# A change to a kernel

A Trainium2 kernel in raw Bass. Each change is traced through the code before it is run; then its result is given, and at the end why.

## The inputs

From the reference program:

~~~python
kernel_name = 'mk_adj_ffn_d1_adj_r2_12a894'
_drawn_inputs = setup_inputs
def setup_inputs(seed: int=0):
    np.random.seed(seed)
    _w = jnp.asarray
    def _rec_inputs():
        import jax
        import jax.numpy as jnp
        _gk = jax.random.key(seed)
        x = -0.0005207 + 1.001 * jax.random.normal(jax.random.fold_in(_gk, 1), (4096, 128), jnp.float32)
        _a = jax.random.bernoulli(jax.random.fold_in(_gk, 2), 0.00195312, (4096, 4096))
        _af = _a.astype(jnp.float32)
        adj = _af
        return (x, adj)
    x, adj = _rec_inputs()
    def _L0_gnn_setup():
        import jax, jax.numpy as jnp
        import numpy as np
        N, M, D = (4096, 4096, 128)
        GAMMA = 0.1
        NEG = -9000000000000000.0
        XAVIER_GAIN = 1.414
        key = jax.random.key(seed)
        k1, k2, k3, k4, k5 = jax.random.split(key, 5)
        input1 = jax.random.normal(k1, (N, D), dtype=jnp.float32)
        input2 = jax.random.normal(k2, (M, D), dtype=jnp.float32)
        adj = (jax.random.uniform(k3, (N, M)) < 0.004).astype(jnp.float32)
        std = XAVIER_GAIN * float(np.sqrt(2.0 / (D + 1)))
        a1 = jax.random.normal(k4, (D, 1), dtype=jnp.float32) * std
        a2 = jax.random.normal(k5, (D, 1), dtype=jnp.float32) * std
        return {'input1': input1, 'input2': input2, 'adj': adj, 'a1': a1, 'a2': a2}
    _L0_gnn_all = _L0_gnn_setup()
    _L0_gnn_in = {k: v for k, v in _L0_gnn_all.items() if k in ('input2', 'a1', 'a2')}
    del _L0_gnn_all
    def _L0_ffn_setup():
        import jax, jax.numpy as jnp
        import numpy as np
        IN_CH = 128
        OUT_CH = 128
        key = jax.random.key(seed)
        kx, kw, kb = jax.random.split(key, 3)
        x = jax.random.normal(kx, (8, 2048, IN_CH), dtype=jnp.float32)
        bound = 1.0 / np.sqrt(IN_CH)
        weight = jax.random.uniform(kw, (OUT_CH, IN_CH), dtype=jnp.float32, minval=-bound, maxval=bound)
        bias = jax.random.uniform(kb, (OUT_CH,), dtype=jnp.float32, minval=-bound, maxval=bound)
        return {'x': x, 'weight': weight, 'bias': bias}
    _L0_ffn_all = _L0_ffn_setup()
    _L0_ffn_in = {k: v for k, v in _L0_ffn_all.items() if k in ('weight', 'bias')}
    del _L0_ffn_all
    return {'x': x, 'adj': adj, 'L0_gnn_input2': _L0_gnn_in['input2'], 'L0_gnn_a1': _L0_gnn_in['a1'], 'L0_gnn_a2': _L0_gnn_in['a2'], 'L0_ffn_weight': _L0_ffn_in['weight'], 'L0_ffn_bias': _L0_ffn_in['bias']}
def setup_inputs(seed=0):
    import zlib
    import numpy as np
    out = dict(_drawn_inputs(seed))
    spreads = {}
    factors = {'L0_ffn_bias': 3.466}
    for name, (base, spread) in spreads.items():
        noise = np.random.default_rng([zlib.crc32(name.encode()), seed]).standard_normal(out[name].shape)
        drawn = base * np.exp(spread * noise) if base else spread * noise
        out[name] = jnp.asarray(drawn.astype(out[name].dtype))
    for name, factor in factors.items():
        out[name] = (out[name] * factor).astype(out[name].dtype)
    return out
~~~

## The kernel

This version passes the check below. Parts that the changes do not touch are left out, as marked.

~~~python
from contextlib import ExitStack
from math import log
import concourse.bass as bass
from concourse import mybir
ALU = mybir.AluOpType
ACT = mybir.ActivationFunctionType
AX = mybir.AxisListType
F32 = mybir.dt.float32
F16 = mybir.dt.float16
I32 = mybir.dt.int32
BF16 = mybir.dt.bfloat16
P = 128
N, M, D = 4096, 4096, 128
TILES = 2
CHUNK = TILES * P
CHUNKS = N // CHUNK
# ... lines 17 to 23 stand in the diff
GAMMA = 0.1
WSCALE = 4096.0
LOSCALE = 2048.0
STEEP = -1e30
# ... lines 28 to 31 left out
RANGE_AT = CHUNKS - 2
# ... lines 33 to 36 left out
def gnn_ffn(nc, x, adj, in2, a1, a2, w_t, bias, s1_rows, out):
    with ExitStack() as ctx:
        def sb(name, shape, dt):
            return ctx.enter_context(nc.sbuf_tensor(name, shape, dt))
        def ps(name, shape, dt):
# ... lines 42 to 52 stand in the diff
            "p (t d) -> p t d", d=D)
        scratch = minus[1][:, :, :].rearrange("p a b -> p (a b)").bitcast(F32)
        val = [scratch[:, b * QJ * D:(b + 1) * QJ * D].rearrange("p (t d) -> p t d", d=D)
               for b in range(4)]
        val_u, val_v = val[0:2], val[2:4]
        late = sb("late", [P, 5, TILES * D], F32)
        xn = late[:, 0, :].rearrange("p (t d) -> p t d", d=D)
        xn_t = late[:, 1, :]
        x1_bias = late[:, 2, :].rearrange("p (t d) -> p t d", d=D)
# ... lines 62 to 76 stand in the diff
        g_col = sb("g_col", [P, 1], F32)
        bd_arg = sb("bd_arg", [P, 2, JT], F32)
        bd = sb("bd", [P, 2, JT], F32)
        d_lifted = sb("d_lifted", [P, JT], F32)
        b_lifted = sb("b_lifted", [P, JT], F32)
        b_rest = sb("b_rest", [P, JT], F32)
        x_pre = [sb(f"x_pre{b}", [P, TILES, D], F32) for b in range(2)]
        x_res = [sb(f"x_res{b}", [P, TILES, D], F32) for b in range(2)]
        pre_st = sb("pre_st", [P, TILES, 6], F32)
        pre_mv = sb("pre_mv", [P, TILES, 2], F32)
# ... lines 87 to 92 left out
        ac = [sb(f"ac{b}", [P, 3, TILES], F32) for b in range(2)]
        s1_bc = [sb(f"s1_bc{b}", [P, CHUNK], F32) for b in range(2)]
# ... lines 95 to 103 stand in the diff
        post_var = sb("post_var", [P, TILES], F32)
        post_rstd = sb("post_rstd", [P, TILES], F32)
        in2_top = sb("in2_top", [P, QUARTERS], F32)
        range_col = sb("range_col", [P, 8], F32)
        outside = sb("outside", [1, 1], I32)
        acc_y = [ps(f"acc_y{t}", [P, 512], F32) for t in range(TILES)]
        acc_u = [ps(f"acc_u{t}", [P, 512], F32) for t in range(TILES)]
        acc_v = [ps(f"acc_v{t}", [P, 512], F32) for t in range(TILES)]
# ... lines 112 to 122 left out
        halves_m = [as_f32(minus[0]), as_f32(minus[1])]
        gen_mask = [halves_m[q // 2][:, q % 2, :] for q in range(QUARTERS)]
        gen_in2 = weights[0][:, :].bitcast(F32).rearrange(
            "p (t d) -> p t d", d=WC)
        gen_max = weights[2][:, :].bitcast(F32)[:, 0:QUARTERS * CHUNK]
        gen_mcol = post_var
        g_ps = acc_v[1][:, 0:P]
        g_bc_ps = acc_v[1][:, P:P + 1]
        in2_landed = [sem(f"in2_landed{q}") for q in range(QUARTERS)]
# ... lines 132 to 138 stand in the diff
        s1_stored = [sem(f"s1_stored{b}") for b in range(2)]
        s1_spread = sem("s1_spread")
        s1_ready = sem("s1_ready")
# ... lines 142 to 154 left out
        wy_ready = sem("wy_ready")
        s2_ready = sem("s2_ready")
        s2_signs = sem("s2_signs")
# ... lines 158 to 165 left out
        v_val = sem("v_val")
        lifted = sem("lifted")
# ... lines 168 to 170 left out
        u_low = sem("u_low")
        v_low = sem("v_low")
        pre_stats = sem("pre_stats")
        pre_moments = sem("pre_moments")
# ... lines 175 to 181 stand in the diff
        u_done = sem("u_done")
        tile_done = sem("tile_done")
        num_ready = sem("num_ready")
        epi_step = sem("epi_step")
        y_done = sem("y_done")
        lin_step = sem("lin_step")
        y_left = sem("y_left")
        tile_left = sem("tile_left")
# ... lines 190 to 196 left out
        x1b_ready = sem("x1b_ready")
        out_ready = sem("out_ready")
# ... lines 199 to 213 stand in the diff
            return not isinstance(c, int) or c + k < CHUNKS
        def wait_apart(eng, signal, value):
            eng.wait_ge(signal, value)
            eng.sem_inc(waits_apart)
        def range_left(eng):
            eng.wait_ge(outside_ready, 1)
            return eng.value_load(outside[0:1, 0:1], min_val=0, max_val=P)
# ... lines 221 to 248 stand in the diff
            store_s1(1, 1)
            for c in range(CHUNKS):
                b = c % 2
# ... lines 252 to 265 stand in the diff
                if c + 2 < CHUNKS:
                    store_s1(c + 2, b)
            sp.wait_ge(out_ready, CHUNKS - 1)
            sp.dma_start(out[CHUNKS - 2], o_buf[CHUNKS % 2]).then_inc(out_stored[CHUNKS % 2], 16)
            last = (CHUNKS - 1) % 2
            sp.wait_ge(out_ready, CHUNKS)
            sp.dma_start(out[CHUNKS - 1], o_buf[last]).then_inc(out_stored[last], 16)
            count = range_left(sp)
            for b in range(2):
                sp.wait_ge(out_stored[b], 16 * CHUNKS // 2)
            for b in range(2):
                sp.wait_ge(s1_stored[b], 16 * CHUNKS // 2)
            with sp.If(count != 0):
                sp.dma_start(gen_in2[:, :, 0:D], in2.rearrange("p q j d -> p (q j) d")).then_inc(gen_weights, 16)
                with sp.Fori(0, CHUNKS) as n:
                    for q in range(QUARTERS):
                        sp.dma_start(stage[:, q, :], adj[n, q]).then_inc(gen_loaded, 16)
                    sp.dma_start(s1_bc[0][:, :], s1_rows[n].partition_broadcast(P)).then_inc(gen_loaded, 16)
                    sp.dma_start(x_res[0][:, :, :], x[n]).then_inc(gen_loaded, 16)
                    sp.wait_ge(gen_step, GEN * n + GEN)
                    sp.dma_start(out[n], o_buf[0]).then_inc(gen_stored, 16)
                    wait_apart(sp, gen_stored, 16 * n + 16)
        @block.gpsimd
        def _(pool):
            nc.gpsimd.memset(ident[:, :], 0.0).then_inc(ident_zeroed, 1)
            nc.gpsimd.memset(ones[:, :], 1.0)
            nc.gpsimd.memset(neg_half[:, :], -0.5)
# ... lines 293 to 298 stand in the diff
                                        ALU.add).then_inc(pre_pool, 1)
                pool.wait_ge(pre_pool, PRE * n + 1)
# ... lines 301 to 304 left out
                if not isinstance(n, int) or n >= 2:
                    pool.wait_ge(ac_ready, n - 1)
                    pool.wait_ge(s1_spread, n - 1)
                nc.gpsimd.tensor_tensor(pre_s1[b][:, :], pre_dot[b][:, :], pre_rstd[b][:, :],
                                        ALU.mult).then_inc(pre_pool, 1)
            def factors(n, b, first):
# ... lines 311 to 313 left out
                nc.gpsimd.tensor_scalar(pre_h[:, :], pre_s1[b][:, :], g_col[:, 0:1], None,
                                        ALU.add).then_inc(pre_pool, 1)
                wait_apart(pool, pre_pool, PRE * n + 4)
                nc.gpsimd.tensor_scalar(ac_arg[b][:, 0, :], pre_h[:, :], 1.0 - SLOPE, 0.0,
                                        ALU.mult, ALU.min).then_inc(pre_pool, 1)
# ... lines 319 to 337 left out
            def factor_columns():
                pool.wait_ge(bd_ready, 1)
                nc.gpsimd.tensor_scalar(d_lifted[:, :], bd[:, 1, :], WSCALE, 1.0, ALU.mult, ALU.mult)\
                    .then_inc(lifted, 1)
                nc.gpsimd.tensor_scalar(b_lifted[:, :], bd[:, 0, :], WSCALE, 1.0, ALU.mult, ALU.mult)\
                    .then_inc(lifted, 1)
                pool.wait_ge(lifted, 2)
                nc.gpsimd.tensor_copy(w_u[:, :, 0, D], b_lifted[:, :]).then_inc(lifted, 1)
                nc.gpsimd.tensor_copy(w_v[:, :, 0, D], d_lifted[:, :]).then_inc(lifted, 1)
                pool.wait_ge(lifted, 4)
                nc.gpsimd.tensor_tensor(b_rest[:, :], b_lifted[:, :], w_u[:, :, 0, D],
                                        ALU.subtract).then_inc(lifted, 1)
                nc.gpsimd.tensor_tensor(w_v[:, :, 1, D], d_lifted[:, :], w_v[:, :, 0, D],
                                        ALU.subtract).then_inc(factor_cols, 1)
# ... lines 352 to 369 stand in the diff
                    wait_apart(pool, gen_step, GEN * n + 23)
                    nc.gpsimd.tensor_scalar(post_var[:, :], post_mv[:, :, 1], EPS, None,
                                            ALU.add).then_inc(gen_step, 1)
                    pool.wait_ge(gen_step, GEN * n + 24)
                    nc.gpsimd.tensor_tensor(post_rstd[:, :], post_var[:, :], neg_half[:, :],
# ... lines 375 to 393 stand in the diff
            def exps(n, b):
                act.wait_ge(pre_pool, PRE * (n + 1))
                if not isinstance(n, int) or n >= 2:
                    act.wait_ge(tile_left, 2 * n - 2)
                nc.scalar.activation(ac[b][:, :, :], ac_arg[b][:, :, :], ACT.Exp).then_inc(ac_ready, 1)
            def numerator(n, t, b):
                act.wait_ge(u_done, 2 * n + t + 1)
                act.wait_ge(ac_ready, n + 1)
                nc.scalar.activation(num[t][:, :], acc_u[t][:, 0:WC], ACT.Copy,
                                     scale=ac[b][:, 0, t:t + 1]).then_inc(num_ready, 1)
            def copy_spread(n, b):
                act.wait_ge(s1_spread, n + 1)
                if not isinstance(n, int) or n >= 2:
                    act.wait_ge(steep_done, 4 * n - 4)
                    act.wait_ge(plus_ready, 4 * n - 4)
                    act.wait_ge(s1_stored[b], landed(n, b) - 16)
                nc.scalar.activation(s1_bc[b][:, :], spread_ps, ACT.Copy).then_inc(s1_ready, 1)
            def copy_turned(n):
# ... lines 412 to 414 left out
                nc.scalar.activation(xn_t, xnt_ps, ACT.Copy).then_inc(xnt_ready, 1)
            for q in range(QUARTERS):
                act.wait_ge(in2_landed[q], 16)
                nc.scalar.activation(w_y[:, q * QJ:(q + 1) * QJ, 0, 0:D], in2_f[:, q * QJ:(q + 1) * QJ, :],
                                     ACT.Copy, scale=WSCALE).then_inc(wy_high, 1)
            def high_u(q):
                act.wait_ge(u_val, q + 1)
                nc.scalar.activation(w_u[:, q * QJ:(q + 1) * QJ, 0, 0:D], val_u[q % 2], ACT.Copy,
                                     scale=1.0 / LOSCALE).then_inc(u_high, 1)
# ... lines 424 to 476 stand in the diff
                    else:
                        prepare(step)
                    if step == 3 and ahead(c, 1):
                        exps(c + 1, 1 - b)
                if ahead(c, 2):
                    copy_spread(c + 2, b)
                if inner(c):
                    copy_turned(c - 1)
            run_slots(act, slot)
# ... lines 486 to 493 left out
        def _(pe):
# ... lines 495 to 511 left out
            def linear(n):
                pe.wait_ge(xnt_ready, n + 1)
                pe.wait_ge(s1_ready, n + 4 if not isinstance(n, int) else min(n + 4, CHUNKS))
                if inner(n):
                    pe.wait_ge(out_ready, n)
                if isinstance(n, int) and n == RANGE_AT:
                    pe.wait_ge(range_step, 5)
                    nc.tensor.matmul(outside_ps, range_col[:, 6:7], ones[:, 0:1],
                                     start=True, stop=True).then_inc(outside_summed, 1)
                for t in range(TILES):
                    ins = nc.tensor.matmul(ffn_ps[:, cols(t)], xn_t[:, cols(t)], wt_sb[:, :],
                                           start=True, stop=True)
                ins.then_inc(ffn_done, 1)
            def quarter(acc, left, right, t, q):
                for jt in range(q * QJ, (q + 1) * QJ):
                    ins = nc.tensor.matmul(acc[:, 0:2 * WC], left[:, jt, cols(t)],
                                           right[:, jt, :, :].rearrange("p a b -> p (a b)"),
                                           start=(jt == 0), stop=(jt == JT - 1))
                return ins
            def product(acc, left, right, t, ready, c):
                for q in range(QUARTERS):
                    if t == 0:
                        pe.wait_ge(ready, 4 * c + q + 1)
                    ins = quarter(acc, left, right, t, q)
                return ins
            pe.wait_ge(consts_ready, 1)
            spread(0, 0)
            pe.wait_ge(smax_ready, 1)
# ... lines 540 to 600 stand in the diff
                        if t == 1:
                            if ahead(c, 2):
# ... lines 603 to 614 stand in the diff
            with pe.If(range_left(pe) != 0):
                pe.wait_ge(gen_ones, 1)
                with pe.Fori(0, CHUNKS) as n:
# ... lines 618 to 642 left out
        def _(dve):
            def pre_start(n, b):
# ... lines 645 to 647 left out
                for t in range(TILES):
                    nc.vector.bn_stats(pre_st[:, t, :], x_pre[b][:, t, :]).then_inc(pre_stats, 1)
                wait_apart(dve, pre_stats, TILES * (n + 1))
                for t in range(TILES):
                    nc.vector.bn_aggr(pre_mv[:, t, :], pre_st[:, t, :]).then_inc(pre_moments, 1)
                if not inner(n):
                    dve.wait_ge(a1_landed, 16)
# ... lines 655 to 695 stand in the diff
                g = 2 * n + t
                def after(step):
                    dve.wait_ge(epi_step, EPI * g + step)
                dve.wait_ge(num_ready, g + 1)
                nc.vector.scalar_tensor_tensor(out=num2[t][:, :], in0=acc_u[t][:, WC:2 * WC],
                                               scalar=ac[b][:, 1, t:t + 1], in1=num[t][:, :],
                                               op0=ALU.mult, op1=ALU.add).then_inc(epi_step, 1)
                after(1)
                dve.wait_ge(tile_done, g + 1)
                nc.vector.scalar_tensor_tensor(out=num[t][:, :], in0=acc_v[t][:, 0:WC],
                                               scalar=ac[b][:, 2, t:t + 1], in1=num2[t][:, :],
                                               op0=ALU.mult, op1=ALU.add).then_inc(epi_step, 1)
                after(2)
                nc.vector.scalar_tensor_tensor(out=num2[t][:, :], in0=acc_v[t][:, WC:2 * WC],
                                               scalar=ac[b][:, 2, t:t + 1], in1=num[t][:, :],
                                               op0=ALU.mult, op1=ALU.add).then_inc(epi_step, 1)
                after(3)
                nc.vector.tensor_scalar(zc[t][:, 0:1], num2[t][:, D:WC], TINY, None, ALU.max).then_inc(epi_step, 1)
# ... lines 714 to 724 stand in the diff
            def post_start(n):
                if inner(n):
                    wait_apart(dve, post_pool, 2 * n)
                wait_apart(dve, tile_left, 2 * n + 2)
# ... lines 729 to 739 left out
            def finish(n, b):
                dve.wait_ge(ffn_done, n + 1)
                dve.wait_ge(x1b_ready, n + 1)
                if not isinstance(n, int) or n >= 2:
                    dve.wait_ge(out_stored[b], 16 * (n // 2) if isinstance(n, int) else 8 * (n - b))
# ... lines 745 to 749 left out
            def range_check(q):
# ... lines 751 to 764 left out
                nc.vector.tensor_tensor(range_col[:, 7:8], range_col[:, 3:4], range_col[:, 4:5],
                                        ALU.mult).then_inc(range_ops, 1)
                dve.wait_ge(range_ops, 4)
                nc.vector.tensor_tensor(range_col[:, 0:1], range_col[:, 7:8], range_col[:, 5:6],
                                        ALU.mult).then_inc(range_ops, 1)
# ... lines 770 to 772 left out
            nc.vector.memset(w_y[:, :, 0, D:WC], 1.0)
            nc.vector.memset(w_y[:, :, 1, D:WC], 0.0)
            dve.wait_ge(a2_landed, 16)
            for q in range(QUARTERS):
# ... lines 777 to 783 stand in the diff
            ins.then_inc(s2_ready, 1)
            def low_y(q):
                qs = slice(q * QJ, (q + 1) * QJ)
                dve.wait_ge(wy_high, q + 1)
                nc.vector.scalar_tensor_tensor(out=w_y[:, qs, 1, 0:D], in0=in2_f[:, qs, :], scalar=WSCALE,
                                               in1=w_y[:, qs, 0, 0:D], op0=ALU.mult,
                                               op1=ALU.subtract).then_inc(wy_ready, 1)
            def value_u(q):
                qs = slice(q * QJ, (q + 1) * QJ)
                if q >= 2:
                    dve.wait_ge(u_low, q - 1)
                nc.vector.scalar_tensor_tensor(
                    out=val_u[q % 2], in0=in2_f[:, qs, :], scalar=WSCALE * LOSCALE,
                    in1=bd[:, 0, qs].unsqueeze(2).to_broadcast([P, QJ, D]),
                    op0=ALU.mult, op1=ALU.mult).then_inc(u_val, 1)
            def low_u(q):
                qs = slice(q * QJ, (q + 1) * QJ)
                dve.wait_ge(u_high, q + 1)
# ... lines 802 to 815 stand in the diff
                dve.wait_ge(v_val, q + 1)
                nc.vector.tensor_tensor(w_v[:, qs, 1, 0:D], val_v[q % 2], w_v[:, qs, 0, 0:D],
# ... lines 818 to 828 stand in the diff
            nc.vector.tensor_scalar(bd_arg[:, 0, :], s2[:, :], g_col[:, 0:1], None,
                                    ALU.subtract).then_inc(bd_arg_ready, 1)
            nc.vector.tensor_scalar(bd_arg[:, 1, :], s2[:, :], g_col[:, 0:1], SLOPE,
                                    ALU.subtract, ALU.mult).then_inc(bd_arg_ready, 1)
# ... lines 833 to 861 stand in the diff
                if ahead(c, 2):
                    pre_start(c + 2, b)
# ... lines 864 to 875 stand in the diff
                        epilogue(c, 0, b)
# ... lines 877 to 883 stand in the diff
            run_slots(dve, slot)
            last = CHUNKS - 1
            post_end(last, last % 2)
            finish(last, last % 2)
            with dve.If(range_left(dve) != 0):
                dve.wait_ge(gen_weights, 16)
                nc.vector.memset(gen_in2[:, :, D:WC], 1.0).then_inc(gen_ones, 1)
                with dve.Fori(0, CHUNKS) as n:
                    quarters = range(QUARTERS)
                    def after(step):
                        dve.wait_ge(gen_step, GEN * n + step)
# ... lines 895 to 997 left out
        "adj": adj_tiles,
# ... lines 999 to 1011 left out
~~~

## The check

Each version is built for the chip and then run in the instruction-level simulator with its race detector on. The run must end, and the outputs must be finite and agree with the reference within bounds. A version can fail by a data race, a semaphore race, a deadlock, NaN or inf, wrong values, a read of memory that it has not written, or a refusal by the build. The simulator fills memory that was never written with NaN and refuses most reads of bytes that still belong to an earlier tile.

## Change 1, to the kernel above

~~~diff
--- before.py
+++ after.py
@@ -17,7 +17,7 @@
 JT = M // P
 QUARTERS = 4
 QJ = JT // QUARTERS
-RJ = 6
+BUFS = 4
 WC = D + 1
 EPS = 1e-5
 SLOPE = 0.2
@@ -42,11 +42,13 @@
             return ctx.enter_context(nc.psum_tensor(name, shape, dt))
         def sem(name):
             return ctx.enter_context(nc.semaphore(name))
-        stage = sb("stage", [P, QUARTERS, QJ * CHUNK], F32)
-        adj_b = [sb(f"adj_b{b}", [P, JT, CHUNK], BF16) for b in range(2)]
+        adj_all = sb("adj_all", [P, BUFS, JT, CHUNK], BF16)
+        adj_b = [adj_all[:, b, :, :] for b in range(BUFS)]
+        stage = adj_all[:, 2:4, :, :].rearrange("p f a b -> p (f a b)").bitcast(F32).rearrange(
+            "p (q r) -> p q r", q=QUARTERS)
         plus = [sb(f"plus{b}", [P, JT, CHUNK], BF16) for b in range(2)]
         minus = [sb(f"minus{b}", [P, JT, CHUNK], BF16) for b in range(2)]
-        steep = sb("steep", [P, 2, RJ, CHUNK], BF16)
+        steep = sb("steep", [P, 2, QJ, CHUNK], BF16)
         weights = [sb(f"weights_{k}", [P, JT * 2 * WC], F16) for k in "yuv"]
         w_y, w_u, w_v = [w[:, :].rearrange("p (t a b) -> p t a b", a=2, b=WC) for w in weights]
         in2_f = plus[1][:, :, :].rearrange("p a b -> p (a b)").bitcast(F32).rearrange(
@@ -62,15 +64,13 @@
         o_buf = [late[:, 3 + b, :] for b in range(2)]
         product_out = plus[0][:, :, :].rearrange("p a b -> p (a b)").bitcast(F32)
         a1_bc = sb("a1_bc", [P, D], F32)
-        a2_bc = sb("a2_bc", [P, D], F32)
+        a2_bc = steep[:, 1, QJ - 1, :].bitcast(F32)
         bias_bc = sb("bias_bc", [P, D], F32)
         wt_sb = sb("wt_sb", [P, D], F32)
         ident = sb("ident", [P, P], F32)
         ones = sb("ones", [P, P], F32)
         neg_half = sb("neg_half", [P, TILES], F32)
-        junk = sb("junk", [P, TILES, D], F32)
         s2 = sb("s2", [P, JT], F32)
-        neg_s2 = sb("neg_s2", [P, JT], F32)
         steep_s2 = sb("steep_s2", [P, JT], F32)
         s2_max = sb("s2_max", [P, 1], F32)
         top = sb("top", [P, 1], F32)
@@ -95,9 +95,9 @@
         num = [sb(f"num{t}", [P, WC], F32) for t in range(TILES)]
         num2 = [sb(f"num2_{t}", [P, WC], F32) for t in range(TILES)]
         lin = [sb(f"lin{t}", [P, D], F32) for t in range(TILES)]
-        lin2 = [sb(f"lin2_{t}", [P, D], F32) for t in range(TILES)]
+        lin2 = [[sb(f"lin2_{b}_{t}", [P, D], F32) for t in range(TILES)] for b in range(2)]
         zc = [sb(f"zc{t}", [P, 3], F32) for t in range(TILES)]
-        deg = [sb(f"deg{t}", [P, 1], F32) for t in range(TILES)]
+        deg = [[sb(f"deg{b}_{t}", [P, 1], F32) for t in range(TILES)] for b in range(2)]
         x1 = [sb(f"x1_{b}", [P, TILES, D], F32) for b in range(2)]
         post_st = sb("post_st", [P, TILES, 6], F32)
         post_mv = sb("post_mv", [P, TILES, 2], F32)
@@ -132,7 +132,7 @@
         a2_landed = sem("a2_landed")
         a1_landed = sem("a1_landed")
         ffn_w_landed = sem("ffn_w_landed")
-        adj_landed = [sem(f"adj_landed{q}") for q in range(QUARTERS)]
+        adj_landed = [[sem(f"adj_landed{b}_{q}") for q in range(QUARTERS)] for b in range(BUFS)]
         xpre_landed = [sem(f"xpre_landed{b}") for b in range(2)]
         xres_landed = [sem(f"xres_landed{b}") for b in range(2)]
         out_stored = [sem(f"out_stored{b}") for b in range(2)]
@@ -175,7 +175,6 @@
         pre_pool = sem("pre_pool")
         pre_scaled = sem("pre_scaled")
         ac_ready = sem("ac_ready")
-        cast_done = sem("cast_done")
         steep_done = sem("steep_done")
         plus_ready = sem("plus_ready")
         minus_ready = sem("minus_ready")
@@ -199,15 +198,17 @@
         def cols(tile):
             return slice(tile * P, (tile + 1) * P)
         def run_slots(eng, slot):
-            for c in range(4):
-                slot(c, c % 2)
-            with eng.Fori(2, CHUNKS // 2 - 1) as pair:
-                slot(2 * pair, 0)
-                slot(2 * pair + 1, 1)
-            slot(CHUNKS - 2, 0)
-            slot(CHUNKS - 1, 1)
+            for c in range(BUFS):
+                slot(c, c)
+            with eng.Fori(1, CHUNKS // BUFS - 1) as quad:
+                for k in range(BUFS):
+                    slot(BUFS * quad + k, k)
+            for c in range(CHUNKS - BUFS, CHUNKS):
+                slot(c, c % BUFS)
         def landed(n, b):
             return 16 * (n // 2 + 1) if isinstance(n, int) else 8 * (n - b) + 16
+        def adj_in(n, f):
+            return 16 * (n // BUFS + 1) if isinstance(n, int) else 4 * (n - f) + 16
         def inner(c):
             return not isinstance(c, int) or c >= 1
         def ahead(c, k):
@@ -221,28 +222,20 @@
         block = ctx.enter_context(nc.Block())
         @block.sync
         def _(sp):
-            def load_adj(n, q):
-                sp.dma_start(stage[:, q, :], adj[n, q]).then_inc(adj_landed[q], 16)
             def store_s1(n, b):
                 sp.wait_ge(s1_ready, n + 1)
                 sp.dma_start(s1_rows[n:n + 1, :], s1_bc[b][0:1, :]).then_inc(s1_stored[b], 16)
-            sp.dma_start(a2_bc[:, :], a2.partition_broadcast(P)).then_inc(a2_landed, 16)
+            sp.dma_start(a2_bc, a2.partition_broadcast(P)).then_inc(a2_landed, 16)
             sp.dma_start(in2_f[:, 0:QJ, :], in2[:, 0]).then_inc(in2_landed[0], 16)
             sp.dma_start(a1_bc[:, :], a1.partition_broadcast(P)).then_inc(a1_landed, 16)
             sp.dma_start(x_pre[0][:, :, :], x[0]).then_inc(xpre_landed[0], 16)
             for q in range(1, QUARTERS):
                 sp.dma_start(in2_f[:, q * QJ:(q + 1) * QJ, :], in2[:, q]).then_inc(in2_landed[q], 16)
-            load_adj(0, 0)
             sp.dma_start(x_pre[1][:, :, :], x[1]).then_inc(xpre_landed[1], 16)
-            load_adj(0, 1)
-            load_adj(0, 2)
-            load_adj(0, 3)
-            sp.dma_start(x_res[0][:, :, :], x[0]).then_inc(xres_landed[0], 16)
+            for b in range(2):
+                sp.dma_start(x_res[b][:, :, :], x[b]).then_inc(xres_landed[b], 16)
             sp.dma_start(wt_sb[:, :], w_t).then_inc(ffn_w_landed, 16)
             sp.dma_start(bias_bc[:, :], bias.partition_broadcast(P)).then_inc(ffn_w_landed, 16)
-            for q in range(QUARTERS):
-                sp.wait_ge(cast_done, q + 1)
-                load_adj(1, q)
             sp.wait_ge(pre_scaled, 1)
             sp.dma_start(x_pre[0][:, :, :], x[2]).then_inc(xpre_landed[0], 16)
             store_s1(0, 0)
@@ -252,14 +245,9 @@
                 if c + 3 < CHUNKS:
                     sp.wait_ge(pre_scaled, c + 2)
                     sp.dma_start(x_pre[1 - b][:, :, :], x[c + 3]).then_inc(xpre_landed[1 - b], 16)
-                if c + 1 < CHUNKS:
-                    if c:
-                        sp.wait_ge(y_left, 2 * c)
-                    sp.dma_start(x_res[1 - b][:, :, :], x[c + 1]).then_inc(xres_landed[1 - b], 16)
                 if c + 2 < CHUNKS:
-                    for q in range(QUARTERS):
-                        sp.wait_ge(cast_done, 4 * c + 5 + q)
-                        load_adj(c + 2, q)
+                    sp.wait_ge(y_left, 2 * c + 2)
+                    sp.dma_start(x_res[b][:, :, :], x[c + 2]).then_inc(xres_landed[b], 16)
                 if c >= 2:
                     sp.wait_ge(out_ready, c - 1)
                     sp.dma_start(out[c - 2], o_buf[b]).then_inc(out_stored[b], 16)
@@ -293,6 +281,11 @@
             pool.wait_ge(ident_zeroed, 1)
             nc.gpsimd.affine_select(out=ident[:, :], in_=ident[:, :], compare_op=ALU.not_equal, fill=1.0,
                                     base=0, pattern=[[-1, P]], channel_multiplier=1).then_inc(consts_ready, 1)
+            def load_adj(n):
+                for q in range(QUARTERS):
+                    nc.gpsimd.dma_start(
+                        adj_b[n % BUFS][:, q * QJ:(q + 1) * QJ, :].rearrange("p a b -> p (a b)"),
+                        adj[n, q]).then_inc(adj_landed[n % BUFS][q], 16)
             def row_sums(n, b):
                 wait_apart(pool, pre_moments, TILES * (n + 1))
                 nc.gpsimd.tensor_scalar(pre_var[:, :], pre_mv[:, :, 1], EPS, None,
@@ -352,18 +345,27 @@
                 pool.wait_ge(lifted, 5)
                 nc.gpsimd.tensor_scalar(w_u[:, :, 1, D], b_rest[:, :], LOSCALE, 1.0, ALU.mult, ALU.mult)\
                     .then_inc(factor_cols, 1)
+            pool.wait_ge(in2_landed[1], 16)
+            load_adj(0)
             row_sums(0, 0)
+            load_adj(1)
             factor_columns()
             factors(0, 0, True)
+            load_adj(2)
             row_sums(1, 1)
             factors(1, 1, False)
-            def slot(c, b):
-                if inner(c):
+            load_adj(3)
+            for c in range(CHUNKS):
+                b = c % 2
+                if c + BUFS < CHUNKS:
+                    pool.wait_ge(y_done, 2 * c + 2)
+                    pool.wait_ge(minus_ready, 4 * c + 4)
+                    load_adj(c + BUFS)
+                if c >= 1:
                     post(c - 1, 1 - b)
-                if ahead(c, 2):
+                if c + 2 < CHUNKS:
                     row_sums(c + 2, b)
                     factors(c + 2, b, False)
-            run_slots(pool, slot)
             post(CHUNKS - 1, (CHUNKS - 1) % 2)
             with pool.If(range_left(pool) != 0):
                 with pool.Fori(0, CHUNKS) as n:
@@ -375,19 +377,12 @@
                                             ALU.pow).then_inc(gen_step, 1)
         @block.scalar
         def _(act):
-            def cast(n, q, b):
-                act.wait_ge(adj_landed[q], 16 * (n + 1))
-                if not isinstance(n, int) or n >= 2:
-                    act.wait_ge(y_done, 2 * n - 2)
-                    act.wait_ge(minus_ready, 4 * n - 4)
-                nc.scalar.activation(adj_b[b][:, q * QJ:(q + 1) * QJ, :], stage[:, q, :], ACT.Copy)\
-                    .then_inc(cast_done, 1)
             def sign_tests(n, q, b):
                 h = q % 2
                 if q >= 2 or not isinstance(n, int) or n >= 1:
                     act.wait_ge(plus_ready, 4 * n + q - 1)
-                for k in range(RJ):
-                    jt = (q + 1) * QJ - RJ + k
+                for k in range(QJ):
+                    jt = q * QJ + k
                     ins = nc.scalar.activation(steep[:, h, k, :], s1_bc[b][:, :], ACT.Relu,
                                                bias=steep_s2[:, jt:jt + 1], scale=STEEP)
                 ins.then_inc(steep_done, 1)
@@ -424,53 +419,39 @@
             def high_v(q):
                 act.wait_ge(v_val, q + 1)
                 nc.scalar.activation(w_v[:, q * QJ:(q + 1) * QJ, 0, 0:D], val_v[q % 2], ACT.Copy).then_inc(v_high, 1)
+            def value_v(q):
+                if q >= 2:
+                    act.wait_ge(v_low, q - 1)
+                for k in range(QJ):
+                    jt = q * QJ + k
+                    ins = nc.scalar.activation(val_v[q % 2][:, k, :], in2_f[:, jt, :], ACT.Copy,
+                                               scale=d_lifted[:, jt:jt + 1])
+                ins.then_inc(v_val, 1)
             copy_spread(0, 0)
-            cast(0, 0, 0)
             act.wait_ge(bd_arg_ready, 2)
             nc.scalar.activation(bd[:, :, :], bd_arg[:, :, :], ACT.Exp).then_inc(bd_ready, 1)
-            cast(0, 1, 0)
-            act.wait_ge(s2_signs, 2)
+            act.wait_ge(s2_signs, 1)
             act.wait_ge(s1_ready, 1)
-            high_u(0)
-            high_v(0)
-            sign_tests(0, 0, 0)
-            cast(0, 2, 0)
-            high_u(1)
-            high_v(1)
-            sign_tests(0, 1, 0)
-            cast(0, 3, 0)
-            copy_spread(1, 1)
-            high_u(2)
-            high_v(2)
-            sign_tests(0, 2, 0)
-            cast(1, 0, 1)
-            cast(1, 1, 1)
-            high_u(3)
-            high_v(3)
-            sign_tests(0, 3, 0)
-            cast(1, 2, 1)
-            cast(1, 3, 1)
+            act.wait_ge(lifted, 1)
+            for q in range(QUARTERS):
+                value_v(q)
+                high_v(q)
+                high_u(q)
+                sign_tests(0, q, 0)
+                if q == 2:
+                    copy_spread(1, 1)
             exps(0, 0)
-            def slot(c, b):
+            def slot(c, f):
+                b = f % 2
                 def prepare(q):
                     if ahead(c, 1):
                         if q == 0:
                             act.wait_ge(s1_ready, c + 2)
-                        if isinstance(c, int) and c == 1:
-                            if q == 0:
-                                cast(2, 0, 0)
-                                cast(2, 1, 0)
-                        elif inner(c):
-                            cast(c + 1, q, 1 - b)
                         sign_tests(c + 1, q, 1 - b)
-                order = [0, 1, "first", "second", 2, 3] if isinstance(c, int) and c == 0 else \
-                    [0, "cast", 1, "first", "second", 2, 3] if isinstance(c, int) and c == 1 else \
+                order = [0, 1, "first", "second", 2, 3] if isinstance(c, int) and c < 2 else \
                     [0, 1, "first", 2, 3, "second"]
                 for step in order:
-                    if step == "cast":
-                        cast(2, 2, 0)
-                        cast(2, 3, 0)
-                    elif step == "first":
+                    if step == "first":
                         numerator(c, 0, b)
                     elif step == "second":
                         numerator(c, 1, b)
@@ -540,61 +521,66 @@
             nc.tensor.transpose(g_ps[0:1, :], s2_max[:, :], ident[:, :]).then_inc(smax_turned, 1)
             pe.wait_ge(top_ready, 1)
             nc.tensor.matmul(g_bc_ps, ones[0:1, :], top[0:1, :], start=True, stop=True).then_inc(top_spread, 1)
-            def y_product(n, t, b):
+            def y_product(n, t, f):
                 pe.wait_ge(y_left, 2 * n + t - 1)
-                product(acc_y[t], adj_b[b], w_y, t, cast_done, n).then_inc(y_done, 1)
-            for q in range(QUARTERS):
-                pe.wait_ge(cast_done, q + 1)
-                pe.wait_ge(wy_ready, q + 1)
-                for t in range(TILES):
-                    ins = quarter(acc_y[t], adj_b[0], w_y, t, q)
+                for q in range(QUARTERS):
+                    if t == 0:
+                        pe.wait_ge(adj_landed[f][q], adj_in(n, f))
+                    ins = quarter(acc_y[t], adj_b[f], w_y, t, q)
+                ins.then_inc(y_done, 1)
+            def y_quarter(n, q):
+                if n and q == 0:
+                    pe.wait_ge(y_left, 2 * n)
+                pe.wait_ge(adj_landed[n][q], 16)
+                for t in range(TILES):
+                    ins = quarter(acc_y[t], adj_b[n], w_y, t, q)
                     if q == QUARTERS - 1:
                         ins.then_inc(y_done, 1)
+            def masked_quarter(n, q):
+                pe.wait_ge(plus_ready, 4 * n + q + 1)
+                if not n:
+                    pe.wait_ge(u_low, q + 1)
+                for t in range(TILES):
+                    if n and q == 0:
+                        pe.wait_ge(tile_left, t + 1)
+                    ins = quarter(acc_u[t], plus[n], w_u, t, q)
+                    if q == QUARTERS - 1:
+                        ins.then_inc(u_done, 1)
+                pe.wait_ge(minus_ready, 4 * n + q + 1)
+                if not n:
+                    pe.wait_ge(v_low, q + 1)
+                for t in range(TILES):
+                    ins = quarter(acc_v[t], minus[n], w_v, t, q)
+                    if q == QUARTERS - 1:
+                        ins.then_inc(tile_done, 1)
+            for q in range(QUARTERS):
+                pe.wait_ge(wy_ready, q + 1)
+                y_quarter(0, q)
+            for q in range(QUARTERS):
+                y_quarter(1, q)
             spread(1, 1)
             pe.wait_ge(g_ready, 1)
             pe.wait_ge(factor_cols, 2)
-            for q in range(QUARTERS):
-                pe.wait_ge(plus_ready, q + 1)
-                pe.wait_ge(u_low, q + 1)
-                for t in range(TILES):
-                    ins = quarter(acc_u[t], plus[0], w_u, t, q)
-                    if q == QUARTERS - 1:
-                        ins.then_inc(u_done, 1)
-                pe.wait_ge(minus_ready, q + 1)
-                pe.wait_ge(v_low, q + 1)
-                for t in range(TILES):
-                    ins = quarter(acc_v[t], minus[0], w_v, t, q)
-                    if q == QUARTERS - 1:
-                        ins.then_inc(tile_done, 1)
-                if q < 1:
-                    continue
-                if q == 1:
-                    pe.wait_ge(y_left, 2)
-                for p in [q - 1] if q < QUARTERS - 1 else [q - 1, q]:
-                    pe.wait_ge(cast_done, QUARTERS + p + 1)
-                    for t in range(TILES):
-                        ins = quarter(acc_y[t], adj_b[1], w_y, t, p)
-                        if p == QUARTERS - 1:
-                            ins.then_inc(y_done, 1)
+            masked_quarter(0, 0)
+            masked_quarter(0, 1)
+            y_quarter(2, 0)
+            masked_quarter(0, 2)
+            y_quarter(2, 1)
+            masked_quarter(0, 3)
+            y_quarter(2, 2)
+            y_quarter(2, 3)
             spread(2, 0)
-            def slot(c, b):
+            def slot(c, f):
+                b = f % 2
+                if not inner(c):
+                    return
                 if isinstance(c, int) and c == 1:
-                    pe.wait_ge(tile_left, 2)
                     for q in range(QUARTERS):
-                        pe.wait_ge(plus_ready, 4 + q + 1)
-                        for t in range(TILES):
-                            ins = quarter(acc_u[t], plus[1], w_u, t, q)
-                            if q == QUARTERS - 1:
-                                ins.then_inc(u_done, 1)
-                        pe.wait_ge(minus_ready, 4 + q + 1)
-                        for t in range(TILES):
-                            ins = quarter(acc_v[t], minus[1], w_v, t, q)
-                            if q == QUARTERS - 1:
-                                ins.then_inc(tile_done, 1)
+                        masked_quarter(1, q)
                     spread(3, 1)
                     pe.wait_ge(ffn_w_landed, 32)
                     turn(0)
-                elif inner(c):
+                else:
                     for t in range(TILES):
                         pe.wait_ge(tile_left, 2 * c + t - 1)
                         product(acc_u[t], plus[b], w_u, t, plus_ready, c).then_inc(u_done, 1)
@@ -603,12 +589,11 @@
                                 spread(c + 2, b)
                             turn(c - 1)
                         product(acc_v[t], minus[b], w_v, t, minus_ready, c).then_inc(tile_done, 1)
-                if inner(c) and ahead(c, 1):
-                    y_product(c + 1, 0, 1 - b)
-                if inner(c):
-                    linear(c - 1)
-                if inner(c) and ahead(c, 1):
-                    y_product(c + 1, 1, 1 - b)
+                if ahead(c, 2):
+                    y_product(c + 2, 0, (f + 2) % BUFS)
+                linear(c - 1)
+                if ahead(c, 2):
+                    y_product(c + 2, 1, (f + 2) % BUFS)
             run_slots(pe, slot)
             turn(CHUNKS - 1)
             linear(CHUNKS - 1)
@@ -655,41 +640,33 @@
                 for t in range(TILES):
                     dve.wait_ge(pre_moments, TILES * n + t + 1)
                     ins = nc.vector.scalar_tensor_tensor(
-                        out=junk[:, t, :], in0=x_pre[b][:, t, :], scalar=pre_mv[:, t, 0:1], in1=a1_bc[:, :],
+                        out=x_pre[b][:, t, :], in0=x_pre[b][:, t, :], scalar=pre_mv[:, t, 0:1], in1=a1_bc[:, :],
                         op0=ALU.subtract, op1=ALU.mult, accum_out=pre_dot[b][:, t:t + 1])
                 ins.then_inc(pre_scaled, 1)
-            def compare(n, q, b):
-                dve.wait_ge(cast_done, 4 * n + q + 1)
-                for jt in range(q * QJ, (q + 1) * QJ - RJ):
-                    nc.vector.scalar_tensor_tensor(out=plus[b][:, jt, :], in0=s1_bc[b][:, :],
-                                                   scalar=neg_s2[:, jt:jt + 1], in1=adj_b[b][:, jt, :],
-                                                   op0=ALU.is_gt, op1=ALU.mult)
-            def combine(n, q, b):
-                lo, mid, hi = q * QJ, (q + 1) * QJ - RJ, (q + 1) * QJ
+            def masks(n, q, b, f):
+                qs = slice(q * QJ, (q + 1) * QJ)
+                dve.wait_ge(adj_landed[f][q], adj_in(n, f))
                 dve.wait_ge(steep_done, 4 * n + q + 1)
-                nc.vector.tensor_tensor(plus[b][:, mid:hi, :], adj_b[b][:, mid:hi, :], steep[:, q % 2, :, :],
+                nc.vector.tensor_tensor(plus[b][:, qs, :], adj_b[f][:, qs, :], steep[:, q % 2, :, :],
                                         ALU.is_gt).then_inc(plus_ready, 1)
                 dve.wait_ge(plus_ready, 4 * n + q + 1)
-                nc.vector.tensor_tensor(minus[b][:, lo:hi, :], adj_b[b][:, lo:hi, :], plus[b][:, lo:hi, :],
+                nc.vector.tensor_tensor(minus[b][:, qs, :], adj_b[f][:, qs, :], plus[b][:, qs, :],
                                         ALU.subtract).then_inc(minus_ready, 1)
-            def masks(n, q, b):
-                compare(n, q, b)
-                combine(n, q, b)
             def linear_part(n, t, b):
                 g = 2 * n + t
                 y_scale = (1.0 - GAMMA) / WSCALE
                 if t == 0:
                     dve.wait_ge(xres_landed[b], landed(n, b))
                 dve.wait_ge(y_done, g + 1)
-                if inner(n):
-                    dve.wait_ge(tile_left, g - 1)
+                if not isinstance(n, int) or n >= 2:
+                    dve.wait_ge(tile_left, g - 3)
                 nc.vector.scalar_tensor_tensor(out=lin[t][:, :], in0=acc_y[t][:, 0:D], scalar=y_scale,
                                                in1=x_res[b][:, t, :], op0=ALU.mult,
                                                op1=ALU.add).then_inc(lin_step, 1)
-                nc.vector.tensor_scalar(deg[t][:, :], acc_y[t][:, D:WC], GAMMA, None,
+                nc.vector.tensor_scalar(deg[b][t][:, :], acc_y[t][:, D:WC], GAMMA, None,
                                         ALU.mult).then_inc(lin_step, 1)
                 dve.wait_ge(lin_step, 2 * g + 2)
-                nc.vector.scalar_tensor_tensor(out=lin2[t][:, :], in0=acc_y[t][:, WC:WC + D], scalar=y_scale,
+                nc.vector.scalar_tensor_tensor(out=lin2[b][t][:, :], in0=acc_y[t][:, WC:WC + D], scalar=y_scale,
                                                in1=lin[t][:, :], op0=ALU.mult,
                                                op1=ALU.add).then_inc(y_left, 1)
             def epilogue(n, t, b):
@@ -714,11 +691,11 @@
                 after(4)
                 nc.vector.reciprocal(zc[t][:, 1:2], zc[t][:, 0:1]).then_inc(epi_step, 1)
                 after(5)
-                nc.vector.tensor_tensor(zc[t][:, 2:3], zc[t][:, 1:2], deg[t][:, :], ALU.mult).then_inc(epi_step, 1)
+                nc.vector.tensor_tensor(zc[t][:, 2:3], zc[t][:, 1:2], deg[b][t][:, :], ALU.mult).then_inc(epi_step, 1)
                 after(6)
                 dve.wait_ge(y_left, g + 1)
                 nc.vector.scalar_tensor_tensor(out=x1[b][:, t, :], in0=num2[t][:, 0:D], scalar=zc[t][:, 2:3],
-                                               in1=lin2[t][:, :], op0=ALU.mult, op1=ALU.add)\
+                                               in1=lin2[b][t][:, :], op0=ALU.mult, op1=ALU.add)\
                     .then_inc(epi_step, 1)
                 after(7)
                 nc.vector.bn_stats(post_st[:, t, :], x1[b][:, t, :]).then_inc(tile_left, 1)
@@ -777,7 +754,7 @@
                 dve.wait_ge(in2_landed[q], 16)
                 for jt in range(q * QJ, (q + 1) * QJ):
                     ins = nc.vector.tensor_tensor_reduce(product_out[:, jt * D:(jt + 1) * D], in2_f[:, jt, :],
-                                                         a2_bc[:, :], 1.0, 0.0, ALU.mult, ALU.add,
+                                                         a2_bc, 1.0, 0.0, ALU.mult, ALU.add,
                                                          s2[:, jt:jt + 1])
                 if q == 0:
                     pre_start(0, 0)
@@ -802,14 +779,6 @@
                 dve.wait_ge(u_val, q + 1)
                 nc.vector.scalar_tensor_tensor(out=w_u[:, qs, 1, 0:D], in0=w_u[:, qs, 0, 0:D], scalar=-LOSCALE,
                                                in1=val_u[q % 2], op0=ALU.mult, op1=ALU.add).then_inc(u_low, 1)
-            def value_v(q):
-                qs = slice(q * QJ, (q + 1) * QJ)
-                if q >= 2:
-                    dve.wait_ge(v_low, q - 1)
-                nc.vector.scalar_tensor_tensor(
-                    out=val_v[q % 2], in0=in2_f[:, qs, :], scalar=WSCALE,
-                    in1=bd[:, 1, qs].unsqueeze(2).to_broadcast([P, QJ, D]),
-                    op0=ALU.mult, op1=ALU.mult).then_inc(v_val, 1)
             def low_v(q):
                 qs = slice(q * QJ, (q + 1) * QJ)
                 dve.wait_ge(v_high, q + 1)
@@ -818,11 +787,10 @@
                                         ALU.subtract).then_inc(v_low, 1)
             dve.wait_ge(s2_ready, 1)
             nc.vector.tensor_reduce(s2_max[:, :], s2[:, :], AX.X, ALU.max).then_inc(smax_ready, 1)
+            nc.vector.tensor_scalar(steep_s2[:, :], s2[:, :], STEEP, None, ALU.mult).then_inc(s2_signs, 1)
             low_y(0)
             dve.wait_ge(smax_turned, 1)
             nc.vector.tensor_reduce(top[0:1, :], g_ps[0:1, :], AX.X, ALU.max).then_inc(top_ready, 1)
-            nc.vector.tensor_scalar(neg_s2[:, :], s2[:, :], -1.0, None, ALU.mult).then_inc(s2_signs, 1)
-            nc.vector.tensor_scalar(steep_s2[:, :], s2[:, :], STEEP, None, ALU.mult).then_inc(s2_signs, 1)
             dve.wait_ge(top_spread, 1)
             nc.vector.tensor_copy(g_col[:, :], g_bc_ps).then_inc(g_ready, 1)
             dve.wait_ge(g_ready, 1)
@@ -833,29 +801,28 @@
             low_y(1)
             dve.wait_ge(bd_ready, 1)
             value_u(0)
-            value_v(0)
             low_y(2)
-            dve.wait_ge(s2_signs, 2)
-            dve.wait_ge(s1_ready, 1)
+            low_y(3)
             for q in range(QUARTERS):
-                compare(0, q, 0)
                 low_u(q)
                 low_v(q)
-                if q == 0:
-                    low_y(3)
                 if q < QUARTERS - 1:
                     value_u(q + 1)
-                    value_v(q + 1)
+                if q == 0:
+                    for t in range(TILES):
+                        linear_part(0, t, 0)
+                masks(0, q, 0, 0)
                 if q == 0:
                     pre_start(1, 1)
-                combine(0, q, 0)
                 if q == 1:
                     for t in range(TILES):
-                        linear_part(0, t, 0)
-            def slot(c, b):
+                        linear_part(1, t, 1)
+            def slot(c, f):
+                b = f % 2
                 if inner(c):
-                    for t in range(TILES):
-                        linear_part(c, t, b)
+                    if ahead(c, 1):
+                        for t in range(TILES):
+                            linear_part(c + 1, t, 1 - b)
                     if not isinstance(c, int) or c >= 2:
                         finish(c - 2, b)
                     post_end(c - 1, 1 - b)
@@ -864,12 +831,10 @@
                 if isinstance(c, int) and c == CHUNKS - 1:
                     for q in range(QUARTERS):
                         range_check(q)
-                if ahead(c, 1):
-                    dve.wait_ge(s1_ready, c + 2)
-                    if not inner(c):
-                        dve.wait_ge(u_low, QUARTERS)
-                        dve.wait_ge(v_low, QUARTERS)
-                order = [0, 1, "first", "second", 2, 3] if isinstance(c, int) and c == 0 else \
+                if not inner(c):
+                    dve.wait_ge(u_low, QUARTERS)
+                    dve.wait_ge(v_low, QUARTERS)
+                order = [0, "first", "second", 1, 2, 3] if isinstance(c, int) and c == 0 else \
                     [0, 1, "first", 2, 3, "second"]
                 for step in order:
                     if step == "first":
@@ -877,7 +842,7 @@
                     elif step == "second":
                         epilogue(c, 1, b)
                     elif ahead(c, 1):
-                        masks(c + 1, step, 1 - b)
+                        masks(c + 1, step, 1 - b, (f + 1) % BUFS)
                 post_start(c)
                 if not ahead(c, 1):
                     finish(c - 1, 1 - b)
~~~

### Trace

1. Hunks in order.
- Constants: `RJ` goes and `BUFS = 4` comes.
- SBUF: `adj_all` holds four bf16 chunk buffers. `stage` becomes a view of buffers 2 and 3. `steep` widens to `QJ` columns. `a2_bc` becomes a view of `steep[:, 1, 7]`. `junk` and `neg_s2` go. `lin2` and `deg` double.
- Semaphores: `adj_landed` becomes 4x4 and `cast_done` goes.
- `run_slots` unrolls by four, and `adj_in` is new.
- sp: adj loads go, and `x_res` is loaded two chunks ahead.
- pool: casting adj DMAs, with its slots unrolled in Python.
- act: casts go, `value_v` arrives, and all sign tests run here.
- pe: y products run two chunks ahead.
- dve: `compare` goes, `pre_start` writes `x_pre` in place, and `linear_part` runs one chunk ahead.

2. Views. `stage` needs 4 x 2048 x 4 = 32768 bytes, and buffers 2 and 3 give 2 x 32 x 256 x 2 = 32768. Its printed use is inside `sp.If(count != 0)`. `a2_bc` is 256 bf16 = 512 bytes = 128 fp32, which is right for D.

3. Space, per partition, since the total is near 208 KiB.
- adj_all 65536, plus and minus 65536, steep 8192, weights 3 x 16512 = 49536: 188800.
- late 5120, five 512-byte constants 2560: 196480.
- s2, steep_s2, bd_arg, bd and the three lifted tiles 1152: 197632.
- x_pre and x_res 4096, s1_bc 2048: 203776.
- num and num2 2064, lin 1024, lin2 2048, x1 2048: 210960.
- Small tiles, the left-out handful included, come to about 1200 even if padded to 32 bytes each: about 212150.

That leaves roughly 800 bytes. It fits, though the left-out lines 87 to 92 keep this from being exact.

4. Is the adj load legal? The source is fp32 and the destination bf16. The Trainium skill's DMA page ties a cast during DMA to GpSimd, and `nc.gpsimd.dma_start` issues it. The values are 0 and 1, exact in bf16. The destination's partitions come from dim 0.

5. Reuse of an adj buffer. Chunk 4 overwrites buffer 0 at pool c=0, after `y_done >= 2` and `minus_ready >= 4`. PE reads of chunk 0 end at y_done 2; DVE reads by both mask ops end at minus_ready 4. In general the waits are 2c+2 and 4c+4, exactly chunk c. Each `[b][q]` semaphore has one DMA in flight, and its earlier waiters, PE and DVE, have passed by then. Threshold: `adj_in(4, 0)` = 32; symbolic n = 4*quad+4, f=0 gives 16*quad+32, which matches. The last chunk, n=15, f=3, gives 64 after four loads.

6. Can ACT overwrite `a2_bc` while it is read? `sign_tests(0, 1, 0)` writes `steep[:, 1, 7]`. ACT waits `s2_signs >= 1`, incremented by DVE after `dve.wait_ge(s2_ready, 1)`, which the last dot product raises. So the bytes are free by then.

7. `value_v` on ACT reads `d_lifted` and `in2_f` and writes `val_v` in `minus[1]`. `d_lifted` is pool's first `lifted` increment, and ACT waits `lifted >= 1`. Pool's `b_lifted` is the second and comes from the same stream; every core finishes its share of the first before the second, so 1 means `d_lifted`. Buffer reuse: q=2 waits `v_low >= 1`, which is `low_v(0)`, q=3 waits 2. Is `in2_f` still being read when `masks(1, ...)` writes `plus[1]`? `low_v(q)` waits `v_val >= q+1`, and slot 0 waits `v_low` and `u_low` at 4. Closed. The factor is bd times WSCALE, a power of two, so the values are unchanged.

8. Prologue, looking for a cycle.
- PE runs `y_quarter(0, 0..3)`, needing wy_ready up to 4. DVE issues `low_y(3)` before its quarter loop, so y_done reaches 2.
- DVE q=0: `low_u(0)`, `low_v(0)`, `value_u(1)`, then `linear_part(0)` gives y_left 2, which frees `y_quarter(1, 0)`.
- `masks(0, 0)` needs steep_done 1. ACT gets there after `value_v(0)`, `high_v(0)`, and `high_u(0)` with u_val 1.
- `pre_start(1, 1)` then feeds pool's `row_sums(1, 1)` and PE's `spread(1, 1)`.
- DVE q=1 needs u_high 2, with u_val 2 issued. `linear_part(1)` waits y_done 3, which PE raises before `spread(1, 1)`.
- `y_quarter(2, 0)` waits y_left 4, supplied by that call.
- ACT's `copy_spread(1, 1)` at q=2 comes after the release of `spread(1, 1)`.

No cycle appears. The body of `spread` is left out.

9. Slot 0. ACT's tests for chunk 1 wait plus_ready 3 and 4, already met. DVE takes `masks(1, 0)`, then the epilogues with num_ready 1 and 2, then steps 1, 2, 3. ACT step 2 waits plus_ready 5, given by `masks(1, 0)`. PE's `masked_quarter(1, 0)` waits tile_left 1 and 2 from these epilogues.

10. Steady slot c. PE `y_product(c+2, 0)` waits y_left 2c+3, which DVE raises with `linear_part(c+1, 0)` at the top of its slot c. That call waits y_done 2c+3, made in PE slot c-1. Between those y products sits `linear(c-2)`, which waits `out_ready >= c-2`, given by `finish(c-3)` in DVE slot c-1. That finish waits ffn_done c-2 from PE slot c-2. ACT's slot c-1 supplies `xnt_ready` and `s1_ready` c+2 without needing DVE slot c. For c=4 the numbers are y_left 11, y_done 11, out_ready 2. For c=14 and 15 `ahead(c, 2)` is false, and DVE slot 14 runs `linear_part(15)`.

11. `lin2[b]` and `deg[b]`: chunk 2 overwrites set 0 after `tile_left >= 1` for t=0, which is `epilogue(0, 0)`; later ones wait g-3, that is chunk n-2 at the same t. `x_res[b]`: sp reloads after `y_left >= 2c+2`, when both halves of chunk c are read. `landed(2, 0)` = 32 matches the second load. Each reload is issued before the DVE slot that needs it, and sp's other waits refer to earlier slots.

12. `x_pre` written in place: both `bn_stats` reads finish before `wait_apart(dve, pre_stats, ...)` passes. The DMA refill waits `pre_scaled`, raised by the later of the two writes. Input and output use identical patterns, so element order cannot matter.

13. Mask values: adj > relu(-1e30*(s1+s2)) is 1 only where adj is 1 and the sum is not negative; magnitudes near 1e31 fit bf16. `steep[h]` reuse waits plus_ready 4n+q-1, quarter q-2. `plus[1-b]` is rewritten after DVE passed `tile_done` for chunk c-1, so PE has finished with it. `s1_bc` now has no DVE reader outside the fallback, so the dropped `s1_ready` waits on DVE protect nothing.

14. PSUM. `g_ps` and `g_bc_ps` lie in `acc_v[1]`; PE waits `g_ready` before `masked_quarter(0, 0)`, and the y quarters use other banks. Outside the fallback, each `acc_y` rewrite waits `y_left`.

15. Left-out fallback lines could name `lin2`, `deg` or `junk` in the old form; the printed lines do not show this.

16. No fault follows from the printed lines. The riskiest new access is pool's casting DMA into a live adj buffer, closed by `pool.wait_ge(minus_ready, 4 * c + 4)` with `pool.wait_ge(y_done, 2 * c + 2)`. The remaining doubts are the thin space margin and unseen uses of renamed tiles. The forecast is a pass.

Verdict before the run: it passes the check (chance of passing: 84 in 100).

### Result

The version passed the check. It also gave the right result on a Trainium2 chip.

## Why change 1 passed

A near version failed with a data race:

~~~text
RaceCondition: Single-core race (core 0)
WRITE(junk) without proper synchronization with prior op WRITE(junk) which is DVE instruction #23, but this WRITE is only synchronized with DVE instructions through #22.
[cut]
~~~

From that version to this one:

~~~diff
--- before.py
+++ after.py
@@ -71,5 +71,4 @@
         ones = sb("ones", [P, P], F32)
         neg_half = sb("neg_half", [P, TILES], F32)
-        junk = sb("junk", [P, D], F32)
         s2 = sb("s2", [P, JT], F32)
         steep_s2 = sb("steep_s2", [P, JT], F32)
@@ -642,5 +641,5 @@
                     dve.wait_ge(pre_moments, TILES * n + t + 1)
                     ins = nc.vector.scalar_tensor_tensor(
-                        out=junk[:, :], in0=x_pre[b][:, t, :], scalar=pre_mv[:, t, 0:1], in1=a1_bc[:, :],
+                        out=x_pre[b][:, t, :], in0=x_pre[b][:, t, :], scalar=pre_mv[:, t, 0:1], in1=a1_bc[:, :],
                         op0=ALU.subtract, op1=ALU.mult, accum_out=pre_dot[b][:, t:t + 1])
                 ins.then_inc(pre_scaled, 1)
~~~

The place is the throw-away output of `pre_start`. Only `accum_out` is wanted, yet each trip over `t` must also write a full [P, D] result. The two `scalar_tensor_tensor` instructions carry no semaphore wait for each other: `dve.wait_ge(pre_moments, TILES * n + t + 1)` concerns the earlier `bn_aggr`, and only the last trip has `ins.then_inc(pre_scaled, 1)`.

Here `out=x_pre[b][:, t, :]` gives each `t` its own bytes, so nothing needs ordering between the trips. Writing in place is safe because `wait_apart(dve, pre_stats, TILES * (n + 1))` holds until both `bn_stats` reads are complete. The refill of `x_pre` waits on `pre_scaled`, which the second write raises.

The near version wrote `out=junk[:, :]` for both trips, with `junk` of [P, D]. Its message reports a WRITE of `junk` ordered only through DVE #22 while the prior WRITE is #23. Likely these are the `t` = 0 and `t` = 1 writes of one call. The kernel before the change was protected by `junk[:, t, :]` in a [P, TILES, D] buffer.

The deciding rule comes from the message: consecutive DVE writes to the same bytes need a wait, and queue order does not count. The Trainium skill's VectorE page supports this only for read-after-write.

The trace in hindsight. Step 12 decided it, since it follows the in-place write against the `bn_stats` reads and the DMA refill. It never says that the two trips write different `t` slices, which is exactly what the near version lacked. Recounted: 188800 and 210960 bytes in step 3, thresholds 32 and 64 in step 5, and 11, 11 and 2 in step 10 all hold.

The pass settles the space doubt of step 3 and the worry about old names in step 15, both of which rested on left-out lines. The unseen body of `spread` in step 8 also caused no stop.

To carry over. When a change redirects or shrinks the discarded output of consecutive Vector instructions, check that each writes its own bytes or waits on the previous write. If the output becomes the input buffer, check also its earlier readers and its next refill.
